# A change to a kernel

A Trainium2 kernel in Tile. Each change is traced through the code before it is run; then its result is given, and at the end why.

## The reference

~~~python
import numpy as np
import jax
import jax.numpy as jnp
def _softmax(x, axis=-1):
    return jax.nn.softmax(x, axis=axis)
def _gelu(x):
    return jax.nn.gelu(x, approximate=True)
def _silu(x):
    return jax.nn.silu(x)
def _sigmoid(x):
    return jax.nn.sigmoid(x)
def _layernorm(x, axis=-1, eps=1e-5):
    m = jnp.mean(x, axis=axis, keepdims=True)
    v = jnp.var(x, axis=axis, keepdims=True)
    return (x - m) / jnp.sqrt(v + eps)
def _scatter_add(tgt, idx, src, axis=0):
    return tgt.at[idx].add(src)
def _segment_sum(src, seg, n):
    return jax.ops.segment_sum(src, seg, n)
kernel_name = 'mk_adj_preln_d2_adj_512_031b8b'
def setup_inputs(seed: int = 0):
    np.random.seed(seed)
    _w = jnp.asarray
    def _rec_inputs():
        import jax
        import jax.numpy as jnp
        _gk = jax.random.key(seed)
        x = -8.776e-05 + 1 * jax.random.normal(jax.random.fold_in(_gk, 1), (3327, 512), jnp.float32)
        _w = (1.0 + jnp.arange(3327, dtype=jnp.float32)) ** -0.5
        _w = _w / _w.mean()
        _pij = jnp.clip(0.00240457 * _w[:, None] * _w[None, :], 0.0, 1.0)
        _a = jax.random.uniform(jax.random.fold_in(_gk, 2), (3327, 3327)) < _pij
        _a = jnp.logical_or(_a, jnp.eye(3327, dtype=bool))
        _af = _a.astype(jnp.float32)
        _af = _af * jax.random.uniform(jax.random.fold_in(_gk, 3), (3327, 3327), jnp.float32, 0.05, 1)
        adj = _af
        return x, adj
    x, adj = _rec_inputs()
    def _L0_gnn_setup():
        import jax, jax.numpy as jnp
        import numpy as np
        N, NFEAT, NHID = (10000, 512, 128)
        key = jax.random.key(seed)
        k_x, k_adj, k_w1, k_b1, k_w2, k_b2 = jax.random.split(key, 6)
        x = jax.random.normal(k_x, (N, NFEAT), dtype=jnp.float32)
        adj = jax.random.uniform(k_adj, (N, N), dtype=jnp.float32)
        s1 = 1.0 / np.sqrt(NHID)
        s2 = 1.0 / np.sqrt(NFEAT)
        W1 = jax.random.uniform(k_w1, (NFEAT, NHID), minval=-s1, maxval=s1, dtype=jnp.float32)
        b1 = jax.random.uniform(k_b1, (NHID,), minval=-s1, maxval=s1, dtype=jnp.float32)
        W2 = jax.random.uniform(k_w2, (NHID, NFEAT), minval=-s2, maxval=s2, dtype=jnp.float32)
        b2 = jax.random.uniform(k_b2, (NFEAT,), minval=-s2, maxval=s2, dtype=jnp.float32)
        return {'x': x, 'adj': adj, 'W1': W1, 'b1': b1, 'W2': W2, 'b2': b2}
    _L0_gnn_all = _L0_gnn_setup()
    _L0_gnn_in = {k: v for k, v in _L0_gnn_all.items() if k in ('W1', 'b1', 'W2', 'b2', )}
    del _L0_gnn_all
    def _L1_gnn_setup():
        import jax, jax.numpy as jnp
        import numpy as np
        N = 6144
        D_IN = 512
        D_OUT = 512
        DENSITY = 0.005
        key = jax.random.key(seed)
        ks = jax.random.split(key, 12)
        x = jax.random.normal(ks[0], (N, D_IN), dtype=jnp.float32)
        adj_a = (jax.random.uniform(ks[1], (N, N)) < DENSITY).astype(jnp.float32)
        adj_b = (jax.random.uniform(ks[2], (N, N)) < DENSITY).astype(jnp.float32)
        W_sa = jax.random.normal(ks[3], (D_IN, D_OUT), dtype=jnp.float32) * (1.414 / np.sqrt(D_IN + D_OUT))
        a_sa = jax.random.normal(ks[4], (1, 2 * D_OUT), dtype=jnp.float32) * (1.414 / np.sqrt(1 + 2 * D_OUT))
        stdv = 1.0 / np.sqrt(D_OUT)
        W_gcnb = jax.random.uniform(ks[5], (D_IN, D_OUT), minval=-stdv, maxval=stdv, dtype=jnp.float32)
        b_gcnb = jax.random.uniform(ks[6], (D_OUT,), minval=-stdv, maxval=stdv, dtype=jnp.float32)
        s = 1.0 / np.sqrt(2 * D_IN)
        Wa = jax.random.uniform(ks[7], (1, 2 * D_IN), minval=-s, maxval=s, dtype=jnp.float32)
        ba = jax.random.uniform(ks[8], (1,), minval=-s, maxval=s, dtype=jnp.float32)
        Wb = jax.random.uniform(ks[9], (1, 2 * D_IN), minval=-s, maxval=s, dtype=jnp.float32)
        bb = jax.random.uniform(ks[10], (1,), minval=-s, maxval=s, dtype=jnp.float32)
        return {'x': x, 'adj_a': adj_a, 'adj_b': adj_b, 'W_sa': W_sa, 'a_sa': a_sa, 'W_gcnb': W_gcnb, 'b_gcnb': b_gcnb, 'Wa': Wa, 'ba': ba, 'Wb': Wb, 'bb': bb}
    _L1_gnn_all = _L1_gnn_setup()
    _L1_gnn_in = {k: v for k, v in _L1_gnn_all.items() if k in ('W_sa', 'a_sa', 'W_gcnb', 'b_gcnb', 'Wa', 'ba', 'Wb', 'bb', )}
    del _L1_gnn_all
    return {
        "x": x,
        "adj": adj,
        "L0_gnn_W1": _L0_gnn_in["W1"],
        "L0_gnn_b1": _L0_gnn_in["b1"],
        "L0_gnn_W2": _L0_gnn_in["W2"],
        "L0_gnn_b2": _L0_gnn_in["b2"],
        "L1_gnn_W_sa": _L1_gnn_in["W_sa"],
        "L1_gnn_a_sa": _L1_gnn_in["a_sa"],
        "L1_gnn_W_gcnb": _L1_gnn_in["W_gcnb"],
        "L1_gnn_b_gcnb": _L1_gnn_in["b_gcnb"],
        "L1_gnn_Wa": _L1_gnn_in["Wa"],
        "L1_gnn_ba": _L1_gnn_in["ba"],
        "L1_gnn_Wb": _L1_gnn_in["Wb"],
        "L1_gnn_bb": _L1_gnn_in["bb"],
    }
def reference(x, adj, L0_gnn_W1, L0_gnn_b1, L0_gnn_W2, L0_gnn_b2, L1_gnn_W_sa, L1_gnn_a_sa, L1_gnn_W_gcnb, L1_gnn_b_gcnb, L1_gnn_Wa, L1_gnn_ba, L1_gnn_Wb, L1_gnn_bb):
    import jax
    import jax.numpy as jnp
    def _L0_gnn_ref(x, adj, W1, b1, W2, b2):
        import jax, jax.numpy as jnp
        import numpy as np
        N, NFEAT, NHID = (10000, 512, 128)
        h = jax.nn.relu(adj @ (x @ W1) + b1)
        out = adj @ (h @ W2) + b2
        return out
    def _L1_gnn_ref(x, adj_a, adj_b, W_sa, a_sa, W_gcnb, b_gcnb, Wa, ba, Wb, bb):
        import jax, jax.numpy as jnp
        import numpy as np
        N = 6144
        D_IN = 512
        D_OUT = 512
        DENSITY = 0.005
        type_sum_a = adj_a @ x
        type_sum_b = adj_b @ x
        attn_a = jax.nn.sigmoid(jnp.concatenate([type_sum_a, x], axis=1) @ Wa.T + ba)
        attn_b = jax.nn.sigmoid(jnp.concatenate([type_sum_b, x], axis=1) @ Wb.T + bb)
        h = x @ W_sa
        Hd = h.shape[1]
        s_left = h @ a_sa[0, :Hd]
        s_right = h @ a_sa[0, Hd:]
        scores = s_left[:, None] + s_right[None, :]
        e = jnp.where(adj_a != 0, jnp.exp(-jax.nn.leaky_relu(scores, 0.01)), 0.0)
        attn = e / (jnp.sum(e, axis=1, keepdims=True) + 1e-05)
        x_a = attn @ h
        x_b = adj_b @ (x @ W_gcnb) + b_gcnb
        return jax.nn.sigmoid(attn_a * x_a + attn_b * x_b)
    h = jnp.maximum(_layernorm(x, axis=-1), 0.0)
    x = x + _L0_gnn_ref(h, adj, L0_gnn_W1, L0_gnn_b1, L0_gnn_W2, L0_gnn_b2)
    h = jnp.maximum(_layernorm(x, axis=-1), 0.0)
    x = x + _L1_gnn_ref(h, adj, adj, L1_gnn_W_sa, L1_gnn_a_sa, L1_gnn_W_gcnb, L1_gnn_b_gcnb, L1_gnn_Wa, L1_gnn_ba, L1_gnn_Wb, L1_gnn_bb)
    return x
~~~

## The kernel

This version passes the check below. Parts that the changes do not touch are left out, as marked.

~~~python
from contextlib import ExitStack
from itertools import cycle, groupby
import concourse.bass as bass
import concourse.tile as tile
from concourse import mybir
from concourse.masks import make_identity
from concourse._compat import with_exitstack
F32 = mybir.dt.float32
AF = mybir.ActivationFunctionType
ALU = mybir.AluOpType
BF16 = mybir.dt.bfloat16
F16 = mybir.dt.float16
I32 = mybir.dt.int32
AX = mybir.AxisListType
P = 128
CW = 512
GW = 32
NQ = P // GW
HALF = P // 2
ROW = 520
LEAD = 3, 4
EH = 8
X_EARLY, X_LATE, X_LEAD = 5, 7, 4
SEG = 4
WAKE = 14
W_CHUNK, W_FROM = 5, 16
LISTED = 3
LISTS_FROM = 4
LN_EPS = 1e-5
MADE = "dldldld"
PLAN = """
# ... lines 32 to 36 left out
SPACE, QUIET = 1.4, 20.0
STEP = {"d": 0.93, "x": 0.93, "h": 0.93, "s": 1.1, "t": 0.6, "l": 0.5, "e": 0.0}
SUM_EPS = 1e-5
SLOPE = 0.01
LEAST_SCORE = -8872.0
LEAST_LOGIT = -88.0
TOP = 3, 4, 5, 9, 10, 11, 21, 24
OWN = TOP + (1, 6, 7, 8, 12, 13, 14, 15, 17, 18)
def list_rooms(n_blocks):
    rooms = [0, 8, 7, 5, 4, 4, 4, 4, 4] + n_blocks * [3]
    rooms[21] = rooms[24] = 2
    return rooms[:n_blocks]
# ... lines 49 to 66 left out
):
    nc = tc.nc
    NP, D = x.shape
    HID = W1.shape[1]
    NB = NP // P
    KD = D // P
    chunks = [(c0, min(CW, NP - c0)) for c0 in range(0, NP, CW)]
    back = [(c0, CW) for c0 in range(NP - CW, NP % CW - 1, -CW)]
    if NP % CW:
        back.append((0, NP % CW))
    back[-3:-1] = back[-2], back[-3]
    listed_chunks = back[:LISTED]
    ND = listed_chunks[-1][0]
    dense_chunks = [(c0, min(CW, ND - c0)) for c0 in range(0, ND, CW)]
# ... lines 81 to 84 left out
    NG = NP // GW
# ... lines 86 to 88 left out
    NL = 2 * sum(rooms)
    keep = ctx.enter_context(tc.tile_pool(name="keep", bufs=1))
    dram = ctx.enter_context(tc.tile_pool(name="dram", bufs=1, space=bass.MemoryType.DRAM))
    psA = ctx.enter_context(tc.tile_pool(name="psA", bufs=4, space=bass.MemoryType.PSUM))
    psB = ctx.enter_context(tc.tile_pool(name="psB", bufs=4, space=bass.MemoryType.PSUM))
    def bank(pool, name):
        return pool.tile([P, CW], F32, tag="bank", name=name)
    def kept(shape, name, dtype=F32):
        return keep.tile(shape, dtype, tag=name, name=name)
    ident = kept([P, P], "ident")
    make_identity(nc, ident)
    ones = kept([P, 1], "ones")
    nc.vector.memset(ones, 1.0)
# ... lines 102 to 106 left out
    for _ in range(WAKE):
        nc.tensor.matmul(awake[:, :P], ident, ident, start=True, stop=True)
    W_sa_sb = kept([P, KD, D], "W_sa_sb")
    node = [kept([P, 3], f"node{i}") for i in range(NB)]
    s_left = {}
    s_hub = kept([P, P], "s_hub")
    x1_dram = [dram.tile([P, D], F32, tag=f"x1_{i}", name=f"x1_{i}") for i in range(NB)]
    h_dram = dram.tile([NP, ROW], F32, tag="h_rows", name="h_rows")
    g_dram = dram.tile([NP, HID], F32, tag="g_rows", name="g_rows")
    w_dram = dram.tile([2, D], F32, tag="w_scores", name="w_scores")
# ... lines 117 to 119 left out
    ae = [
        kept([P, 2 * (r + extra[i]), 2 * GW], f"ae{i}") if r else None for i, r in enumerate(rooms)
    ]
    def segments(i):
        r = rooms[i] + extra[i]
        n = -(-r // SEG) - (r == SEG + 1)
        cuts = [-(-r * k // n) for k in range(n + 1)]
        return list(zip(cuts, cuts[1:]))
    hubp = ctx.enter_context(tc.tile_pool(name="hubp", bufs=6))
    a_hub = hubp.tile([P, NB, P], F32, tag="a_hub", name="a_hub", bufs=1)
    es_hub = hubp.tile([P, P], F32, tag="es", name="es_hub", bufs=1)
    NR = 12
    GR = 24
    AE_PER = 2
    rows = [
        hubp.tile([P, 2, ROW], F32, tag=f"rows{k}", name=f"rows{k}", bufs=1) for k in range(NR // 2)
    ]
    hrow = [t[:, k, :] for t in rows for k in range(2)]
    def made_row(i):
        return hrow[place[i] % NR]
    for t in rows:
        nc.vector.memset(t[:, :, D:], 0.0)
    def gather(dst, table, rows, last):
        return nc.gpsimd.indirect_dma_start(
            out=dst, out_offset=None, in_=table,
            in_offset=bass.IndirectOffsetOnAxis(ap=rows, axis=0),
            bounds_check=last, oob_is_err=False,
        )
    adj_groups = adjT.rearrange("j (b i) -> (j b) i", i=GW)
    listed, fetched = set(), [0] * NB
    def gather_adj():
        order = []
        for n, (c0, w) in enumerate(back):
            order += range(c0 // P, (c0 + w) // P)[:: 1 if n < LISTED else -1]
        for i in order:
# ... lines 155 to 157 left out
            for k0, k1 in segments(i):
                for q in range(2):
                    for k in range(max(k0, extra[i]), k1):
# ... lines 161 to 164 left out
                        yield gather(
                            ae[i][:, 2 * k0 + q * (k1 - k0) + k - k0, :GW], adj_groups,
                            row_a[:, f : f + 1], NP * NG - 1,
                        )
    def load_own(i, load):
        n = segments(i)[0][1]
        for k in range(extra[i]):
            for h in range(2):
                cols = slice(i * P + h * HALF, i * P + (h + 1) * HALF)
                rows = slice(0, HALF) if k else cols
                load(
                    ae[i][h * HALF : (h + 1) * HALF, k : k + n + 1 : n, :GW],
                    adjT[rows, cols].rearrange("j (q i) -> j q i", i=GW),
                )
    columns = gather_adj()
    def pace(g, matmul):
        tc.add_manual_dep(
            g.ins, matmul.ins.name,
            mybir.DependencyInfo(mybir.DependencyClass.Sync, mybir.DependencyReason.DATA),
            reason="pace",
        )
    def gather_behind(matmul):
        g = next(columns, None)
        if g is not None:
            pace(g, matmul)
    def queued(*insts):
        behind = ExitStack()
        for inst in insts:
            if inst is not None:
                behind.enter_context(tc.issue_after(inst.ins))
        return behind
    def ln_relu(dst, src, pool, name, stats_behind=(), root_behind=(), relu_behind=()):
        stats = pool.tile([P, 6], F32, tag="bn6", name=f"bn_{name}", bufs=3)
        with queued(*stats_behind):
            nc.vector.bn_stats(stats, src)
        ln = pool.tile([P, 5], F32, tag="ln5", name=f"ln_{name}", bufs=3)
# ... lines 201 to 210 left out
    def ln_relu_by_sum(dst, src, ln, meanwhile):
        mean = nc.vector.tensor_scalar(ln[:, 1:2], ln[:, 0:1], -1.0 / D, None, op0=ALU.mult)
        with queued(mean):
            meanwhile()
        nc.scalar.activation(dst, src, AF.Square, bias=ln[:, 1:2], accum_out=ln[:, 2:3])
        nc.scalar.activation(ln[:, 3:4], ln[:, 2:3], AF.Ln, bias=eps, scale=1.0 / D)
        nc.scalar.activation(ln[:, 4:5], ln[:, 3:4], AF.Exp, scale=-0.5)
        nc.vector.tensor_tensor(ln[:, 0:1], ln[:, 1:2], ln[:, 4:5], ALU.mult)
        return nc.scalar.activation(dst, src, AF.Relu, bias=ln[:, 0:1], scale=ln[:, 4:5])
    def masked_exp(e, adj):
        nc.vector.scalar_tensor_tensor(e, e, SLOPE, e, op0=ALU.mult, op1=ALU.max)
        done = nc.scalar.activation(e, e, AF.Exp, scale=-1.0)
        nc.vector.scalar_tensor_tensor(e, adj, 0.0, e, op0=ALU.not_equal, op1=ALU.mult)
        return done
    def scores(e, s_l, s_r):
        nc.vector.tensor_scalar(e, s_l, s_r, LEAST_SCORE, op0=ALU.add, op1=ALU.max)
    with (
        tc.tile_pool(name="l0", bufs=1) as l0,
        tc.tile_pool(name="l0w", bufs=2) as l0w,
        tc.tile_pool(name="adjp", bufs=6) as adjp,
        ExitStack() as scope,
    ):
        first_pass = scope.enter_context(ExitStack())
        l0p = first_pass.enter_context(tc.tile_pool(name="l0p", bufs=2))
        def load_adj(j, c, name, n=1):
            c0, w = c
            t = adjp.tile([P, 2 * CW], F32, tag="adj", name=f"{name}_{c0}_{j}")
            t = t[:, : n * w].rearrange("p (k i) -> p k i", i=w)
            rows = adjT[j * P : (j + n) * P, c0 : c0 + w]
            nc.sync.dma_start(t, rows.rearrange("(k p) i -> p k i", p=P))
            return t
        NU = D // HID
# ... lines 243 to 246 left out
        b1_col = l0.tile([HID, 1], F32, tag="b1_col", name="b1_col")
        b2_row = l0.tile([P, D], F32, tag="b2_row", name="b2_row")
        W2_sb = l0.tile([HID, D], F32, tag="W2_sb", name="W2_sb")
        w_rows = l0.tile([P, 2, D], F32, tag="w_rows", name="w_rows")
        nc.scalar.dma_start(b1_col, b1)
        HUB_LOADS = 5
        def load_hub(k, load):
            rows = slice(k * NB // HUB_LOADS * P, (k + 1) * NB // HUB_LOADS * P)
            load(
                a_hub[:, k * NB // HUB_LOADS : (k + 1) * NB // HUB_LOADS, :],
                adjT[rows, :P].rearrange("(j p) i -> p j i", p=P),
            )
        def load_weights(k, load):
            if k < KD:
                load(W_sa_sb[:, k, :], W_sa[k * P : (k + 1) * P, :])
            elif k == KD:
                load(W2_sb, W2)
        own_order = iter([
            i for c0, w in back for i in range(c0 // P, (c0 + w) // P) if i in OWN
        ])
        def load_behind(added, n, j):
            def load(out, in_):
                pace(nc.scalar.dma_start(out, in_), added)
            if j == 3 and n <= HUB_LOADS:
                load_hub(n - 1, load)
            if j == 13:
                load_weights(n - 1, load)
            if n > 1 and j in (3, 6, 10, 16, 19):
                for i in own_order:
                    load_own(i, load)
                    break
# ... lines 278 to 280 left out
        def load_x(i):
            xs[i] = l0w.tile([P, D], F32, tag="x", name=f"x_{i}", bufs=X_EARLY)
            x_loaded[i] = nc.sync.dma_start(xs[i], x[i * P : (i + 1) * P, :])
        def normalize(i):
            hs[i] = l0w.tile([P, D], F32, tag="h", name=f"h_{i}", bufs=GR // NU)
            with tc.high_priority():
                scaled[i], _ = ln_relu(
                    hs[i], xs.pop(i), l0w, f"a{i}", [scaled.get(i - 2)],
                    [h_turned.get(i - 3), u_made.get(i - 4)],
                    [h_turned.get(i - 2), u_made.get(i - 3)],
                )
        def turn_h(i):
            h = hs.pop(i)
            pt = bank(psB, f"pt_{i}")
            for k in range(KD):
                nc.tensor.transpose(pt[:, k * P : (k + 1) * P], h[:, k * P : (k + 1) * P], ident)
            hs[i] = hTs[i % 2]
            h_turned[i] = nc.scalar.copy(hs[i].rearrange("p k n -> p (k n)"), pt)
        def make_u(i):
            hT = hs.pop(i)
            pu = bank(psB, f"pu_{i}")
            for k in range(KD):
                nc.tensor.matmul(
                    pu[:, :HID], hT[:, k, :], W1_sb[:, k, :], start=(k == 0), stop=(k == KD - 1)
                )
            u_made[i] = nc.scalar.copy(u[i], pu[:, :HID])
        def make_g(c, acc):
            c0, w = c
            gT = l0w.tile([HID, CW], F32, tag="gT", name=f"gT_{c0}", bufs=3)
            relu = nc.scalar.activation(gT[:, :w], acc[:, :w], AF.Relu, bias=b1_col)
            return relu, lambda: turn_g(c, gT, relu)
        def turn_g(c, gT, relu):
            c0, w = c
            n = w // P
            pg = bank(psB, f"pg_{c0}")
            for b in range(w // P):
                nc.tensor.transpose(pg[:, b * P : (b + 1) * P], gT[:, b * P : (b + 1) * P], ident)
            gs = l0.tile([P, n, HID], F32, tag=f"g{c0}", name=f"g{c0}")
            nc.vector.tensor_copy(gs, pg[:, :w].rearrange("p (b f) -> p b f", f=HID))
            with tc.issue_after(relu.ins):
                nc.scalar.dma_start(g_dram[c0 : c0 + w, :].rearrange("(b p) f -> p b f", p=P), gs)
            for b in range(n):
                g[c0 // P + b] = gs[:, b, :]
        def kept0(shape, name, dtype):
            return l0p.tile(shape, dtype, tag=name, name=name, bufs=1)
        MG = CW // GW
        NT = NB + 1
        begin = kept0([P, MG, NB], "begin", BF16)
        apart = kept0([P, NQ], "apart", BF16)
        before = kept0([P, P], "before", BF16)
        shift = kept0([P, P], "shift", BF16)
        every = kept0([P, P], "every", BF16)
        steps = [kept0([P, MG, NT], f"step{k}", BF16) for k in range(2)]
        limit = kept0([P, NG], "limit", F16)
        size = kept0([P, NG], "size", BF16)
        lower = kept0([P, 1], "lower", F32)
        place_row = kept0([P, max(rooms) * HALF], "place_row", F16)
        place_col = kept0([P, NL], "place_col", F16)
        group_col = kept0([P, NL], "group_col", F16)
        def make_constants():
            nc.vector.memset(begin, 1.0)
            nc.vector.memset(begin[:, :, 0:1], 0.0)
            nc.vector.memset(apart, 1.0)
            for h in range(2):
                nc.vector.memset(apart[h * HALF : (h + 1) * HALF, 2 * h : 2 * h + 2], 0.0)
            for t in steps:
                nc.vector.memset(t[:, :, NB:NT], 1.0)
                nc.vector.memset(t[0:1, :, NB:NT], 0.0)
# ... lines 349 to 358 left out
            nc.gpsimd.affine_select(
                lower, lower, pattern=[[0, 1]], compare_op=ALU.is_ge, fill=0.0, base=-HALF,
                channel_multiplier=1,
            )
            first_iota = nc.gpsimd.iota(
                place_row, pattern=[[1, max(rooms) * HALF]], base=0, channel_multiplier=0,
                allow_small_or_imprecise_dtypes=True,
            )
            tc.add_manual_dep(
# ... lines 368 to 374 left out
            for r, run in groupby(rooms[1:]):
                n = len(list(run))
                cols = slice(first[i0], first[i0] + n * 2 * r)
                nc.gpsimd.memset(limit[:, NQ * i0 : NQ * (i0 + n)], float(r * HALF))
                nc.gpsimd.iota(
                    place_col[:, cols], pattern=[[0, 2 * n], [HALF, r]], base=0,
                    channel_multiplier=1, allow_small_or_imprecise_dtypes=True,
                )
# ... lines 383 to 387 left out
            yield
            for t, by in ((place_col, -float(HALF)), (group_col, 2.0)):
                nc.vector.scalar_tensor_tensor(
                    t, lower.to_broadcast([P, NL]), by, t, op0=ALU.mult, op1=ALU.add
                )
            yield
            for t in ae[1:]:
                nc.gpsimd.memset(t[:, :, :GW], 0.0)
            behind.close()
        def make_lists(nth, most):
            c0, w = back[nth]
            g0, n = c0 // GW, w // GW
            def small(shape, name, dtype, bufs=1):
                return l0p.tile(shape, dtype, tag=name, name=f"{name}_{c0}", bufs=bufs)
            with tc.high_priority():
                flag = small([P, MG, NB], "flag", BF16)
                nc.vector.tensor_scalar(flag[:, :n, :], most[:, :n, :], 0.0, None, op0=ALU.is_gt)
                for b in range(w // P):
                    if extra[c0 // P + b]:
# ... lines 407 to 409 left out
                        if extra[c0 // P + b] > 1:
                            nc.vector.memset(flag[:HALF, groups, 0:1], 0.0)
                upto = small([P, MG, NB], "upto", BF16)
                flat = "p b j -> p (b j)"
# ... lines 414 to 425 left out
            p_off = bank(psB, f"p_off_{c0}")
            nc.tensor.matmul(p_off[:, :n], before, count[:, :n], start=True, stop=True)
            nc.tensor.matmul(p_off[:, MG : MG + n], every, count[:, :n], start=True, stop=True)
            offset = small([P, MG], "offset", F32)
            with tc.high_priority():
# ... lines 431 to 435 left out
            p_sh = bank(psB, f"p_sh_{c0}")
            nc.tensor.matmul(
                p_sh[:, : n * NB], shift, after[:, :n, :].rearrange(flat), start=True, stop=True
            )
# ... lines 440 to 451 left out
            for batch in batches:
# ... lines 453 to 458 left out
                at = l0p.tile([P, CW // NT, 2, HALF], BF16, tag="at", name=f"at_{f0}")
                for i, q in batch:
                    r, k = rooms[i], col[i, q]
                    for h in range(2):
                        b = NQ * i + 2 * h + q - g0
                        nc.vector.tensor_scalar(
                            at[:, k : k + r, h, :],
                            place_row[:, : r * HALF].rearrange("p (k m) -> p k m", m=HALF),
                            offset[:, b : b + 1], None, op0=ALU.is_ge,
                        )
# ... lines 469 to 471 left out
                for i, q in batch:
                    for k in range(col[i, q], col[i, q] + rooms[i]):
                        for h in range(2):
                            nc.tensor.matmul(
                                plv[h * HALF : (h + 1) * HALF, k, :], at[:, k, h, :],
                                step[:, NQ * i + 2 * h + q - g0, :], start=True, stop=True,
                            )
                yield
                past = l0p.tile([P, CW // NT, NB], BF16, tag="past", name=f"past_{f0}", bufs=1)
# ... lines 481 to 484 left out
                jb = l0p.tile([P, CW // NT], F32, tag="jb", name=f"jb_{f0}")
# ... lines 486 to 507 left out
        def score_weights(j, behind):
            if not W_FROM <= j < W_FROM + 2 * KD:
                return
            s, k = divmod(j - W_FROM, KD)
            junk = l0w.tile([P, D], BF16, tag="junk", name=f"junk_w_{s}_{k}", bufs=1)
            with queued(behind):
                nc.vector.scalar_tensor_tensor(
                    junk, W_sa_sb[:, k, :], 1.0, a_rows[s], op0=ALU.mult, op1=ALU.mult,
                    accum_out=w_sums[s][:, k : k + 1],
                )
        def turn_score_weights(behind):
            for s in range(2):
                pw = bank(psB, f"pw_{s}")
                with queued(behind):
                    for k in range(KD):
                        nc.tensor.transpose(
                            pw[:, k * P : (k + 1) * P],
                            w_sums[s][:, k : k + 1].to_broadcast([P, P]), ident,
                        )
                nc.vector.tensor_copy(w_rows[:, s, :], pw)
            nc.scalar.dma_start(w_dram.unsqueeze(0), w_rows[0:1, :, :])
        lists, constants = iter(()), make_constants()
        for n, c in enumerate(back):
# ... lines 531 to 533 left out
            most = l0p.tile([P, MG, NB], F32, tag="most", name=f"most_{c0}")
            if n == W_CHUNK:
                w_sums = [l0w.tile([P, KD], F32, tag="w_col", name=f"w_col_{s}") for s in range(2)]
                a_rows = [
                    l0w.tile([P, D], F32, tag="h", name=f"a_row_{s}", bufs=GR // NU) for s in range(2)
# ... lines 539 to 541 left out
            for j in range(NB):
# ... lines 543 to 554 left out
                a = tile_a[:, j % per, :]
                added = nc.tensor.matmul(
                    acc[:, :w], u[j], a[:, :w], start=(j == 0), stop=(j == NB - 1)
                )
                if n and j == 1:
                    with queued(added):
                        rest_of_g()
                both = 2 if n else 1
                if j % both == 0:
                    tiles = tile_a[:, j % per : j % per + both, :]
                    with queued(scaled[min(j + 3, NB - 1)] if n == 0 else None):
                        reduced = nc.vector.tensor_reduce(
                            most[:, : w // GW, j : j + both],
                            tiles.rearrange("p k (b i) -> p b k i", i=GW),
                            axis=AX.X, op=ALU.max, apply_absolute_value=True,
                        )
                if n == W_CHUNK:
                    score_weights(j, reduced)
                if n > W_CHUNK and j == 4:
                    turn_score_weights(added)
                if j >= LISTS_FROM * CW // w:
                    next(lists, None)
                if j % 4 if w == CW else j % 2:
                    gather_behind(added)
                if n:
                    load_behind(added, n, j)
                if n == 0 and j % 2 == 0:
                    with queued(scaled[min(j + 3, NB - 1)]):
                        next(constants, None)
            for work in (lists, constants):
                for _ in work:
                    pass
            chunk_end, rest_of_g = make_g(c, acc)
            if n == len(back) - 1:
                rest_of_g()
            if n == 3:
                with tc.issue_after(chunk_end.ins):
                    nc.scalar.dma_start(b2_row, b2.partition_broadcast(P))
            lists = make_lists(n, most)
            next(lists)
        assert next(own_order, None) is None
        nc.vector.tensor_scalar(b2_row, b2_row, 0.5, None, op0=ALU.add)
        acc_hub = [bank(psA, f"acc_hub_{k}") for k in range(2)]
        with queued(chunk_end):
            nc.scalar.preload_act_table_set("natural_log_exp_and_others")
        def score(i, h, s, into):
            junk = l0w.tile([P, D], BF16, tag="junk", name=f"junk_{i}_{s}", bufs=1)
            return nc.vector.scalar_tensor_tensor(
                junk, h, 1.0, w_rows[:, s, :], op0=ALU.mult, op1=ALU.mult, accum_out=into
            )
        def store_row(i):
            nc.sync.dma_start(h_dram[i * P : (i + 1) * P, :], made_row(i))
        early = 0, *range(back[0][0] // P, NB)
        rows_made, unmade, unstored = set(), [], []
        last_row, on_pe = [None, None, None], [None]
        def behind_pe():
            return queued(on_pe[0])
        made, sTs = iter(made_order), {}
        x_order, b2_order = iter(made_order), iter(made_order)
        def load_next():
            for i in x_order:
                late = place[i] % (X_EARLY + X_LATE) >= X_EARLY
                pool, tag, bufs = (x_pool[0], "xb", X_LATE) if late else (l0w, "x", X_EARLY)
                xs[i] = pool.tile([P, D], F32, tag=tag, name=f"xb_{i}", bufs=bufs)
                nc.sync.dma_start(xs[i], x[i * P : (i + 1) * P, :])
                break
        def add_b2():
            for i in b2_order:
                nc.vector.tensor_tensor(xs[i], xs[i], b2_row, ALU.add)
                break
        x_pool = []
        def make_row():
            i = next(made)
            load_next()
            x1 = xs.pop(i)
            assert place[i] - NR < len(e_added)
            with tc.high_priority():
                px = bank(psB, f"px_{i}")
                with behind_pe():
                    on_pe[0] = last_row[2] = nc.tensor.matmul(
                        px, sTs.pop(i), W2_sb, start=True, stop=True
                    )
                ln = l0w.tile([P, 5], F32, tag="ln5", name=f"ln_b{i}", bufs=3)
# ... lines 638 to 650 left out
            unstored.append(i)
            while len(unstored) > (0 if place[i] > NB - 7 else 3):
                store_row(unstored.pop(0))
        def turn_scores(c):
            c0, w = c
            blocks = [i for i in range(c0 // P, (c0 + w) // P) if i in early]
            w = len(blocks) * P
            pl = bank(psB, f"pl_{c0}")
            with behind_pe():
                for b, i in enumerate(blocks):
                    on_pe[0] = nc.tensor.transpose(
                        pl[:, b * P : (b + 1) * P], node[i][:, 0:1].to_broadcast([P, P]), ident
                    )
            left = kept([P, w // P, 2 * GW], f"s_left{c0}")
            plv = pl[:, :w].rearrange("p (b i) -> p b i", i=P)
            nc.scalar.copy(left[:HALF], plv[:HALF, :, :HALF])
            nc.scalar.copy(left[HALF:], plv[HALF:, :, HALF:])
            if c0 == 0:
                nc.scalar.copy(s_hub, pl[:, :P])
# ... lines 670 to 672 left out
        def turned_sums(c, sT):
            c0, w = c
            for b in range(w // P):
                sTs[c0 // P + b] = sT[:, b * P : (b + 1) * P]
        added_hubs = [0, 0]
        def add_hub(k, i, s, n):
            added_hubs[k] += 1
            return nc.tensor.matmul(
                acc_hub[k], s, made_row(i)[:, :D], start=(n == 0), stop=(n == NB - 1)
            )
        def rest_of_hubs(k, until):
            last = None
            for n in range(added_hubs[k], until):
                i = made_order[n]
                while k and i not in e_hub:
                    make_e_hub()
                with queued(last):
                    last = add_hub(k, i, e_hub[i] if k else a_hub[:, i, :], n)
                if k:
                    e_added.add(i)
            return last
        def add_hubs():
            def add(k, i, s, n):
                with behind_pe():
                    on_pe[0] = add_hub(k, i, s, n)
            for n, i in enumerate(made_order):
                while i not in rows_made:
                    yield
                add(0, i, a_hub[:, i, :], n)
                if i not in e_hub:
                    make_e_hub()
                yield
                if n:
                    before_i = made_order[n - 1]
                    add(1, before_i, e_hub[before_i], n - 1)
                    e_added.add(before_i)
                    yield
            add(1, made_order[-1], e_hub[made_order[-1]], NB - 1)
        e_hub, e_added, last_e = {}, set(), [None, None]
        def make_e_hub():
            n = len(e_hub)
            if n == NB:
                return
            i = made_order[n]
            if i not in rows_made or n - len(e_added) >= EH:
                return
            e = e_hub[i] = hubp.tile([P, P], F32, tag="e_hub", name=f"e_hub_{i}", bufs=EH)
# ... lines 720 to 725 left out
        def slots():
            for c0, w in listed_chunks:
                for i in range(c0 // P, (c0 + w) // P):
                    for k in range(rooms[i]):
                        for q in range(2):
                            yield first[i] + q * rooms[i] + k
        g_slots, g_rows, g_tile, g_last = list(slots()), {}, [None], [None]
        g_count, owed = {"taken": 0, "summed": 0}, [0.0]
        def gather_g():
            n = g_count["taken"]
            g_count["taken"] += 1
            f = g_slots[n]
            if n % NU == 0:
                g_tile[0] = l0w.tile([P, D], F32, tag="h", name=f"g_row_{f}", bufs=GR // NU)
            g_rows[f] = g_tile[0][:, n % NU * HID : (n % NU + 1) * HID]
            return gather(g_rows[f], g_dram[:, :], row_h[:, f : f + 1], NP - 1)
        def gather_one():
            with queued(g_last[0]):
                n = g_count["taken"]
                if n < len(g_slots) and n // NU * NU < g_count["summed"] // NU * NU + GR:
                    made = gather_g()
                else:
                    made = next(columns, None)
            if made is not None:
                pace(made, on_pe[0])
                g_last[0] = made
        def list_sums():
            for c0, w in listed_chunks:
                acc = bank(psB, f"acc_s_{c0}")
                for b, i in enumerate(range(c0 // P, (c0 + w) // P)):
                    r = rooms[i] + extra[i]
                    assert fetched[i] == 2 * rooms[i]
                    with behind_pe():
                        for k0, k1 in segments(i):
                            for kk in range(k0, k1):
                                for q in range(2):
                                    if kk < extra[i]:
                                        t = g_top if kk else g[i]
                                    else:
                                        t = g_rows.pop(first[i] + q * rooms[i] + kk - extra[i])
                                    for h in range(2):
                                        half_p = slice(h * HALF, (h + 1) * HALF)
                                        part = slice((2 * h + q) * GW, (2 * h + q + 1) * GW)
                                        on_pe[0] = nc.tensor.matmul(
                                            acc[part, b * P : (b + 1) * P],
                                            ae[i][half_p, 2 * k0 + q * (k1 - k0) + kk - k0, :GW],
                                            t[half_p, :], start=(kk == 0), stop=(kk == r - 1),
                                        )
                    g_count["summed"] += 2 * rooms[i]
                    if i * P < c0 + w - P:
                        yield
                s = l0w.tile([P, CW], F32, tag="gT", name=f"s_{c0}", bufs=3)
                with tc.high_priority():
                    nc.scalar.copy(s[:, :w], acc[:, :w])
                yield
                pt = bank(psB, f"pt_s_{c0}")
                with behind_pe():
                    for b in range(w // P):
                        on_pe[0] = nc.tensor.transpose(
                            pt[:, b * P : (b + 1) * P], s[:, b * P : (b + 1) * P], ident
                        )
                sT = l0w.tile([HID, CW], F32, tag="gT", name=f"sT_{c0}", bufs=3)
                with tc.high_priority():
                    nc.scalar.copy(sT[:, :w], pt[:, :w])
                turned_sums((c0, w), sT)
                yield
        hubs = add_hubs()
        g_top = ae[1][:, : HID // GW, GW:]
        for h in range(2):
            nc.scalar.dma_start(
                g_top[h * HALF : (h + 1) * HALF],
                g_dram[:HALF, :].rearrange("j (k f) -> j k f", f=GW),
            )
        order = [i for c0, w in back for i in range(c0 // P, (c0 + w) // P)]
        def dense_sums():
            for c, (c0, w) in enumerate(dense_chunks):
                acc = bank(psA, f"acc_g_{c0}")
                per = 2 * CW // w
                for n, j in enumerate(order):
                    if n % per == 0:
                        a = load_adj(j, (c0, w), "a2", min(per, NB - n))
                    with behind_pe():
                        on_pe[0] = nc.tensor.matmul(
                            acc[:, :w], g[j], a[:, n % per, :], start=(n == 0), stop=(n == NB - 1)
                        )
                    if c == 0 and n >= LISTS_FROM:
                        next(lists, None)
                    if c == 0 and n < 4:
                        gather_behind(on_pe[0])
                    if n == NB - 1:
                        sT = l0w.tile([HID, CW], F32, tag="gT", name=f"sT_{c0}", bufs=3)
                        with tc.high_priority():
                            nc.scalar.copy(sT[:, :w], acc[:, :w])
                        turned_sums((c0, w), sT)
                    yield
                if c == 0:
                    for _ in lists:
                        pass
                    nc.vector.tensor_reduce(overflow, size, axis=AX.X, op=ALU.max)
                    first_pass.close()
                    x_pool.append(scope.enter_context(tc.tile_pool(name="l0x", bufs=1)))
                    for _ in range(X_LEAD):
                        load_next()
        dense, summing, ends = dense_sums(), list_sums(), iter((dense_chunks[0], listed_chunks[0]))
        does = {
            "d": lambda: next(dense, None), "s": lambda: next(summing), "t": lambda: next(summing),
            "x": make_row, "l": lambda: turn_scores(next(ends)), "h": lambda: next(hubs),
            "e": make_e_hub,
        }
        for _ in range(X_EARLY):
# ... lines 836 to 841 left out
        for what in plan:
            does[what]()
            owed[0] += STEP[what]
            left -= STEP[what]
            if owed[0] >= SPACE and left > QUIET:
                owed[0] -= SPACE
                gather_one()
        next(dense, None)
        assert not unstored and next(made, None) is None and next(ends, None) is None
    late_w = ctx.enter_context(tc.tile_pool(name="late_w", bufs=1))
    W_g_sb = late_w.tile([P, KD, D + 2], F32, tag="W_g_sb", name="W_g_sb")
    bg_row = late_w.tile([P, D], F32, tag="bg_row", name="bg_row")
    WH = (D + 2) // 2
# ... lines 855 to 857 left out
    bab_row = late_w.tile([P, 2], F32, tag="bab_row", name="bab_row")
    w_own = late_w.tile([P, 2, D], F32, tag="w_own", name="w_own")
    nc.sync.dma_start(w_own, w_self.partition_broadcast(P))
    nc.sync.dma_start(bab_row, b_ab.partition_broadcast(P))
    def own_logits(i, h, junk):
        for s in range(2):
            nc.vector.scalar_tensor_tensor(
                junk, h[:, :D], 1.0, w_own[:, s, :], op0=ALU.mult, op1=ALU.mult,
                accum_out=node[i][:, 1 + s : 2 + s],
            )
        nc.vector.tensor_tensor(node[i][:, 1:3], node[i][:, 1:3], bab_row, ALU.add)
# ... lines 869 to 877 left out
    def finish(pool, i, p_a, p_b, esum, cuts=(0, D)):
        x1 = pool.tile([P, D], F32, tag="x1", name=f"x1b_{i}")
        nc.sync.dma_start(x1, x1_dram[i])
        f = pool.tile([P, 3], F32, tag="f", name=f"f_{i}")
# ... lines 882 to 886 left out
        r = pool.tile([P, 3], F32, tag="r", name=f"r_{i}")
        nc.vector.reciprocal(r, f)
        nc.vector.tensor_tensor(f[:, 0:1], r[:, 0:1], r[:, 1:2], ALU.mult)
        vb = pool.tile([P, D], F32, tag="vb", name=f"vb_{i}")
        nc.vector.tensor_tensor(vb[:, WH:], p_b[1][:, : D - WH], bg_row[:, WH:], ALU.add)
        read_b = nc.vector.tensor_tensor(vb[:, :WH], p_b[0][:, :WH], bg_row[:, :WH], ALU.add)
        va = pool.tile([P, D], F32, tag="va", name=f"va_{i}")
# ... lines 894 to 901 left out
    with tc.tile_pool(name="spw", bufs=2) as spw:
        gathered, combined = [None], []
        own = [
            spw.tile([P, 2, ROW], F32, tag=f"hr{k}", name=f"hr{k}", bufs=1) for k in range(10)
# ... lines 906 to 908 left out
        def fetch_ae(n):
            for _ in range(n):
                with queued(gathered[0]):
                    gathered[0] = next(columns, None) or gathered[0]
        h_own = {}
        def load_row(i):
            h_own[i] = h = spw.tile([P, ROW], F32, tag="h_own", name=f"h_own_{i}", bufs=3)
            nc.sync.dma_start(h, h_dram[i * P : (i + 1) * P, :])
        def own_scores(i):
            if i not in s_left:
                nc.vector.scalar_tensor_tensor(
                    junk, h_own[i][:, :D], 1.0, w_left, op0=ALU.mult, op1=ALU.mult,
                    accum_out=node[i][:, 0:1],
                )
            own_logits(i, h_own[i], junk)
        def turn_score(i):
            if i in s_left:
                return None
            pl = bank(psB, f"pl_{i}")
            turned = nc.tensor.transpose(pl[:, :P], node[i][:, 0:1].to_broadcast([P, P]), ident)
            s_left[i] = spw.tile([P, 2 * GW], F32, tag="s_left", name=f"s_left_{i}", bufs=3)
            for h in range(2):
                half_p = slice(h * HALF, (h + 1) * HALF)
                nc.scalar.copy(s_left[i][half_p], pl[half_p, h * HALF : (h + 1) * HALF])
            return turned
        def attend(i, seg):
            r = rooms[i]
# ... lines 936 to 939 left out
            if k0 == 0:
                taken[i] = {"es": spw.tile([P, 2, GW], F32, tag="es", name=f"es_{i}")}
            es = taken[i]["es"]
            s_l = s_left[i].rearrange("p (q i) -> p q i", q=2)
            both = ae[i][:, 2 * k0 : 2 * k1, :]
            e = both[:, :, GW:]
            hr = taken[i][k0] = []
            for k in range(n):
# ... lines 948 to 954 left out
                for q in lists:
# ... lines 956 to 960 left out
                    lead = LEAD[i < NB - 8]
                    if k0 + k + q == extra[i] and len(combined) >= lead:
                        pace(gathered[0], combined[-lead])
                nc.vector.tensor_tensor(
                    e.rearrange("p (q k) i -> p k q i", q=2)[:, k],
                    s_l, hr[k][:, :, D : D + 1].to_broadcast([P, 2, GW]), ALU.add,
                )
            nc.vector.tensor_scalar(e, e, LEAST_SCORE, None, op0=ALU.max)
            exp = masked_exp(e, both[:, :, :GW])
            part = es
            if k0:
                part = spw.tile([P, 2, GW], F32, tag="part", name=f"part_{i}_{k0}")
# ... lines 973 to 978 left out
        def sums(i, seg):
# ... lines 980 to 984 left out
            for k in range(n):
                for q in range(2):
                    for h in range(2):
                        half_p = slice(h * HALF, (h + 1) * HALF)
                        added = nc.tensor.matmul(
                            taken[i]["acc"][h][q * HALF : (q + 1) * HALF, :],
                            both[half_p, q * n + k, :], taken[i][k0][k][half_p, q, :D],
                            start=(k0 + k == 0), stop=(k1 == rooms[i] + extra[i] and k == n - 1),
                        )
            return added
        def turn(i, ty, both_engines, tyT=None, halves=range(2)):
            tyT = tyT or spw.tile([P, KD, 2, P], F32, tag="tyT", name=f"tyT_{i}")
            for h in halves:
                pt = bank(psA, f"ptt_{i}_{h}")
                for k in range(KD):
                    moved = nc.tensor.transpose(
                        pt[:, k * P : (k + 1) * P], ty[h][:, k * P : (k + 1) * P], ident
                    )
                if i:
                    dst = tyT[:, :, :, h * HALF : (h + 1) * HALF].rearrange(
                        "p k s (g i) -> p k s g i", i=GW
                    )
                    src = pt.rearrange("p (k g s i) -> p k s g i", k=KD, g=2, s=2)
                else:
                    dst, src = tyT[:, :, h, :], pt.rearrange("p (k n) -> p k n", k=KD)
                if h and both_engines:
                    for s in range(2):
                        nc.scalar.copy(dst[:, :, s], src[:, :, s])
# ... lines 1013 to 1015 left out
        def add_up(i, es, p_s):
            if i:
                for h in range(2):
                    half_p = slice(h * HALF, (h + 1) * HALF)
                    last = nc.tensor.matmul(
                        p_s[half_p, :], es[half_p].rearrange("p q i -> p (q i)"), ones[half_p],
                        start=True, stop=True,
                    )
            else:
                last = nc.tensor.matmul(p_s, es, ones, start=True, stop=True)
            return last
        def weigh(i, tyT, es, cuts=(0, D), sums_first=False, between=None):
# ... lines 1028 to 1031 left out
            for n in (1, 0):
                for k in range(KD):
                    last = nc.tensor.matmul(
                        p_b[n][:, :WH], tyT[:, k, 0, :], W_g_sb[:, k, n * WH : (n + 1) * WH],
                        start=(k == 0), stop=(k == KD - 1),
                    )
            p_a = [bank(psA if n else psB, f"p_a_{i}_{n}") for n in range(len(cuts) - 1)]
            with queued(between(last) if between else None):
                for p, c0, c1 in zip(p_a, cuts, cuts[1:]):
                    for k in range(KD):
                        last = nc.tensor.matmul(
                            p[:, : c1 - c0], tyT[:, k, 1, :], W_sa_sb[:, k, c0:c1],
                            start=(k == 0), stop=(k == KD - 1),
# ... lines 1045 to 1050 left out
        def copy_out(i, acc, both_engines=False):
            ty = [spw.tile([P, D], F32, tag=f"ty{h}", name=f"ty_{i}_{h}") for h in range(2)]
            copied = nc.scalar.copy(ty[0], acc[0])
            if both_engines:
                nc.vector.tensor_copy(ty[1], acc[1])
            else:
                copied = nc.scalar.copy(ty[1], acc[1])
            return ty, copied
        ty = [spw.tile([P, D], F32, tag=f"ty{h}", name=f"ty_0_{h}") for h in range(2)]
# ... lines 1060 to 1166 left out
    with tc.If(over > 0):
        with (
            tc.tile_pool(name="again", bufs=1) as again,
            tc.tile_pool(name="again_w", bufs=2) as again_w,
        ):
            W2_sb = again.tile([HID, D], F32, tag="W2_again", name="W2_again")
            nc.sync.dma_start(W2_sb, W2)
            b2_row = again.tile([P, D], F32, tag="b2_again", name="b2_again")
            nc.sync.dma_start(b2_row, b2.partition_broadcast(P))
            nc.vector.tensor_scalar(b2_row, b2_row, 0.5, None, op0=ALU.add)
            w_rows = again.tile([P, 2, D], F32, tag="w_again", name="w_again")
            for s in range(2):
                nc.sync.dma_start(w_rows[:, s, :], w_dram[s, :].partition_broadcast(P))
            gs = again.tile([P, NB, HID], F32, tag="g_again", name="g_again")
            nc.sync.dma_start(gs, g_dram.rearrange("(j p) f -> p j f", p=P))
            def load_some(j, c0, w, name):
                t = again_w.tile([P, CW], F32, tag="adj", name=f"{name}_{c0}_{j}")
                nc.sync.dma_start(t[:, :w], adjT[j * P : (j + 1) * P, c0 : c0 + w])
                return t
            for c0, w in listed_chunks:
# ... lines 1187 to 1192 left out
                sT = again_w.tile([HID, CW], F32, tag="sT", name=f"sT_again_{c0}", bufs=1)
                nc.scalar.copy(sT[:, :w], acc[:, :w])
                for b in range(w // P):
                    i = c0 // P + b
                    x1 = again_w.tile([P, D], F32, tag="x1", name=f"x1_again_{i}")
# ... lines 1198 to 1205 left out
                    h = again_w.tile([P, ROW], F32, tag="h", name=f"h_again_{i}")
                    nc.vector.memset(h[:, D:], 0.0)
                    ln_relu(h[:, :D], x1, again_w, f"again{i}")
                    for s, into in ((1, h[:, D : D + 1]), (0, node[i][:, 0:1])):
                        junk = again_w.tile([P, D], BF16, tag="junk", name=f"junk_again_{i}_{s}", bufs=1)
# ... lines 1211 to 1215 left out
                    own_logits(
                        i, h, again_w.tile([P, D], BF16, tag="junk", name=f"junk_again_{i}", bufs=1)
                    )
        with (
            tc.tile_pool(name="l1", bufs=1) as l1,
            tc.tile_pool(name="l1w", bufs=2) as l1w,
        ):
            xh = [t[:, : D + 1] for t in hrow]
            for i in range(NR, NB):
                xh.append(l1.tile([P, D + 1], F32, tag=f"xh{i}", name=f"xh{i}"))
            for i in range(NB):
                nc.sync.dma_start(xh[i], h_dram[i * P : (i + 1) * P, : D + 1])
            def load_all(j, c, name):
                c0, w = chunks[c]
                t = l1w.tile([P, CW], F32, tag="adj", name=f"{name}_{c}_{j}")
                nc.sync.dma_start(t[:, :w], adjT[j * P : (j + 1) * P, c0 : c0 + w])
                return t
            def to_sbuf(c, acc, tag):
                w = chunks[c][1]
                t = l1.tile([P, KD, CW], F32, tag=tag, name=f"{tag}_{c}")
                for k in range(KD):
                    if k % 2:
                        nc.vector.tensor_copy(t[:, k, :w], acc[k][:, :w])
                    else:
                        nc.scalar.copy(t[:, k, :w], acc[k][:, :w])
                return t
            for c in range(len(chunks)):
# ... lines 1243 to 1250 left out
                s_all = l1w.tile([P, CW], F32, tag="s_all", name=f"s_all_{c}")
# ... lines 1252 to 1262 left out
                esum = l1w.tile([P, CW], F32, tag="esum", name=f"esumd_{c}", bufs=1)
                nc.vector.memset(esum, 0.0)
                for j in range(NB):
                    a = load_all(j, c, "a4")
                    e = l1w.tile([P, CW], F32, tag="e", name=f"e_{c}_{j}", bufs=1)
# ... lines 1268 to 1295 left out
def kernel(**inputs):
# ... lines 1297 to 1327 left out
    args = [
        nc.dram_tensor(k, v.shape, _mybir.dt.from_np(v.dtype), kind="ExternalInput").ap()
        for k, v in arrays.items()
    ]
    args.append(nc.dram_tensor("out_0_dram", (n_pad, d), F32, kind="ExternalOutput").ap())
# ... lines 1333 to 1337 left out
~~~

## The check

Each version is built for the chip and then run in the instruction-level simulator with its race detector on. The run must end, and the outputs must be finite and agree with the reference within bounds. A version can fail by a data race, a semaphore race, a deadlock, NaN or inf, wrong values, a read of memory that it has not written, or a refusal by the build. The simulator fills memory that was never written with NaN and refuses most reads of bytes that still belong to an earlier tile. Tile gives a tile its slot at its first write; tiles of one tag take their slots in the order in which the code first writes them, while other ready work may be reordered; a deadlock over slots is found when the kernel is built.

## Change 1, to the kernel above

~~~diff
--- before.py
+++ after.py
@@ -314,13 +314,14 @@
             n = w // P
             pg = bank(psB, f"pg_{c0}")
             for b in range(w // P):
-                nc.tensor.transpose(pg[:, b * P : (b + 1) * P], gT[:, b * P : (b + 1) * P], ident)
+                turned = nc.tensor.transpose(pg[:, b * P : (b + 1) * P], gT[:, b * P : (b + 1) * P], ident)
             gs = l0.tile([P, n, HID], F32, tag=f"g{c0}", name=f"g{c0}")
             nc.vector.tensor_copy(gs, pg[:, :w].rearrange("p (b f) -> p b f", f=HID))
             with tc.issue_after(relu.ins):
                 nc.scalar.dma_start(g_dram[c0 : c0 + w, :].rearrange("(b p) f -> p b f", p=P), gs)
             for b in range(n):
                 g[c0 // P + b] = gs[:, b, :]
+            return turned
         def kept0(shape, name, dtype):
             return l0p.tile(shape, dtype, tag=name, name=name, bufs=1)
         MG = CW // GW
@@ -585,8 +586,6 @@
                 for _ in work:
                     pass
             chunk_end, rest_of_g = make_g(c, acc)
-            if n == len(back) - 1:
-                rest_of_g()
             if n == 3:
                 with tc.issue_after(chunk_end.ins):
                     nc.scalar.dma_start(b2_row, b2.partition_broadcast(P))
@@ -808,6 +807,9 @@
                         on_pe[0] = nc.tensor.matmul(
                             acc[:, :w], g[j], a[:, n % per, :], start=(n == 0), stop=(n == NB - 1)
                         )
+                    if c == 0 and n == 1:
+                        with behind_pe():
+                            on_pe[0] = rest_of_g()
                     if c == 0 and n >= LISTS_FROM:
                         next(lists, None)
                     if c == 0 and n < 4:
~~~

### Trace

1. Hunks in order.
   - `turn_g`: the last transpose into `pg` (psB, tag "bank") is named `turned`.
   - `turn_g`: it now returns `turned`.
   - First-pass loop: the call of `rest_of_g()` for the last chunk, straight after `make_g`, is removed.
   - `dense_sums`: at `c == 0 and n == 1`, `rest_of_g()` is called under `behind_pe()` and its result goes into `on_pe[0]`. What moves with it: a psB bank, tile `g0`, `g[0]`, `g[1]`, and the DMA into `g_dram[0:256]`.

2. Which chunk moves? x has 3327 rows, and the reference tiles of 128 make NP 3328 and NB 26; NP % 512 = 256. `back` starts as 2816, 2304, 1792, 1280, 768, 256, then (0, 256). The swap exchanges 768 and 256. The last entry is (0, 256), so the moved work makes blocks 0 and 1 of g.

3. Does the return value suit its uses? The lambda in `make_g` returns what `turn_g` returns. With w = 256 the transpose loop runs twice, b = 0 and 1, so `turned` is bound to a TensorE instruction. `behind_pe()` takes `on_pe[0].ins`, which is the matmul of n = 1 in chunk 0. Inside `turn_g`, the nested `issue_after(relu.ins)` still covers the scalar DMA. The earlier call at `n and j == 1` ignores the result. This closes.

4. Is `g[j]` present for the dense matmuls? `order` is 22..25, 18..21, 14..17, 10..13, 2..5, 6..9, 0, 1. At n = 0 block 22 is read, at n = 1 block 23; blocks 0 and 1 come at n = 24 and 25. The new call at n = 1 fills them in time. `list_sums` reads `g[i]` only for i in the listed chunks, blocks 14 to 25, made in the first pass. The SBUF side closes.

5. Do slots hold? `gT_0` has one of 3 "gT" buffers. The next "gT" tiles visible are `sT_0` at n = 25 and the `list_sums` tiles; the relu result is read by the moved transposes at n = 1. `pg_0` takes one psB bank of 4 and is released by the vector copy. `gs` lies in `l0`, which stays open beyond `first_pass.close()`. No slot cycle shows in the printed lines, though the head of the plan is left out.

6. Who reads `g_dram[0:256]` through DRAM? Two readers exist. `gather_g` reads the whole table through `row_h`. The other is `g_top`:
   `nc.scalar.dma_start(g_top[h * HALF : (h + 1) * HALF], g_dram[:HALF, :].rearrange(...))`, for h = 0 and 1. It reads rows 0 to 63, which lie in the moved chunk.

7. When is that read traced? It stands directly after `hubs = add_hubs()`, in straight-line code. `def dense_sums()` comes after it, and `dense = dense_sums()` after that. A generator body runs only on a `next` of `dense`, so `n == 1` cannot be reached before both `g_top` loads are recorded, whatever lines 836 to 841 and the plan hold.

8. Could dependency tracking bring the write forward? Dependencies follow traced order. Writes of `g_dram` traced before the load cover rows 256 to 3327, from chunks 2816, 2304, 1792, 1280, 256 and 768; chunk 768 is flushed during the last chunk at j = 1. None touches rows 0 to 63. The store of rows 0 to 255 is traced later, so it becomes a write that must wait for the read. That is a tracked pair, hence ordered and no race, but ordered the wrong way round. The load always takes bytes of `g_dram` that the kernel has never written.

9. Do those bytes matter? `list_sums` uses `t = g_top if kk else g[i]` for kk = 1 where `extra[i]` is 2, and multiplies it into `acc`. The `extra` values are left out; wherever one is 2 in a listed block, the bytes that the load brings are for the sums. The load itself reads the unwritten bytes in any case.

10. `gather_g`: two steps of 0.93 reach SPACE 1.4, so the first such gather may follow the second plan step. If those are "d" twice, the n = 1 store precedes it in the trace. The plan is left out, so this place stays open; it is not needed for the finding.

11. Forecast: first met, and on every schedule, is the `g_top` load of `g_dram[:64]` ahead of its only writer. It should show as a read of never-written memory. NaN appearing is the other face of the same fault. Deadlock and race have no support in the printed lines.

Verdict before the run: it reads memory that it has not written, or goes out of bounds (chance of passing: 4 in 100).

### Result

The version produced NaN or inf.

~~~text
NonfiniteError: g_rows_147 has 8192 nan elements, 100%
~~~

## Trying a fix

Steps 6 to 8 found this fault. Tile `g_dram` is named "g_rows", so `g_rows_147` is that table. The 8192 elements are one `g_top` load, 64 rows of `HID` 128, all NaN because their only store is now traced later, at `n == 1`. The loads have to follow it.

~~~diff
--- before.py
+++ after.py
@@ -791,9 +791,4 @@
         hubs = add_hubs()
         g_top = ae[1][:, : HID // GW, GW:]
-        for h in range(2):
-            nc.scalar.dma_start(
-                g_top[h * HALF : (h + 1) * HALF],
-                g_dram[:HALF, :].rearrange("j (k f) -> j k f", f=GW),
-            )
         order = [i for c0, w in back for i in range(c0 // P, (c0 + w) // P)]
         def dense_sums():
@@ -811,4 +806,9 @@
                         with behind_pe():
                             on_pe[0] = rest_of_g()
+                        for h in range(2):
+                            nc.scalar.dma_start(
+                                g_top[h * HALF : (h + 1) * HALF],
+                                g_dram[:HALF, :].rearrange("j (k f) -> j k f", f=GW),
+                            )
                     if c == 0 and n >= LISTS_FROM:
                         next(lists, None)
~~~

Both loads are now traced after the store of rows 0 to 255, so each waits for it. No tile is added. The open risk is in the left-out lines: a `gather_g` or a `list_sums` step before `n == 1` would still come too early. The first "s" needs six gathered rows, and gathers are spaced by 1.4, so the plan likely opens with "d" steps. A psB slot cycle is unlikely. Chance of passing: 86 in 100.

The patched version passed the check.

The run confirms that loads traced after `rest_of_g()` read written rows. The patch cures the fault and keeps every line of the change; Tile orders the pair by the data alone. The patched version was not run on a chip. That the plan "likely opens with "d" steps" was a guess at left-out lines, marked as such; the pass shows no NaN from a gather, but not the plan's order. The two edits were run only together.

## Why change 1 failed

The deciding rule is Tile's: dependencies follow traced order, so a load traced before its only writer takes the old contents. Before the change, `rest_of_g()` for the last chunk stood straight after `make_g`, ahead of both `g_top` loads in straight-line code, and Tile made them wait for the store.

A chip would be harmed too (not run). The DRAM bytes would be whatever was there, multiplied into the sums of the listed blocks where `extra[i]` is 2.

The trace in hindsight. The forecast named the right fault. Steps 6 to 8 decided it, but step 6's "Two readers exist" is short by one: the load of `gs` under `tc.If(over > 0)` reads all of `g_dram`. It is traced after the moved store, so the finding stands. Recounted: NP 3328, 26 blocks, the chunk order, and blocks 0 and 1 at n = 24 and 25 all hold.

The read that step 11 names is the one that was met. The check reports it as NaN in `g_rows` itself, at the source of the load, and not under the kind of failure that the verdict names.

Step 9 rests on left-out `extra` values, and step 10 on the left-out plan. The patched version keeps `rest_of_g()` at `n == 1` and passes, so the gathers of step 10 met no NaN on the tested inputs.

To carry over. When a write to a DRAM table is moved to a place that is traced later, list every reader of those rows and compare the point where each is traced with the new place of the write; in a Python generator, that is the `next` that reaches it. A load of those rows that is traced between the old and the new place must move behind the write, or the write must stay ahead of it.
